# A change to a kernel

A Trainium2 kernel in raw Bass. Each change is traced through the code before it is run; then its result is given, and at the end why.

## The inputs

The reference program's inputs, by name, type and shape:

~~~text
x: float32 [8, 256, 128]
ctx_1024: float32 [8, 1601, 128]
mask_SxS2_fk0: float32 [256, 1601]
g_xattn: float32 [1]
g_ffn: float32 [1]
L0_xattn_Wq: float32 [128, 128]
L0_xattn_bq: float32 [128]
L0_xattn_Wk: float32 [128, 128]
L0_xattn_bk: float32 [128]
L0_xattn_Wv: float32 [128, 128]
L0_xattn_bv: float32 [128]
L0_xattn_Wo: float32 [128, 128]
L0_xattn_bo: float32 [128]
L0_ffn_W_fc: float32 [512, 128]
L0_ffn_b_fc: float32 [512]
L0_ffn_A_fc: float32 [16, 128]
L0_ffn_B_fc: float32 [512, 16]
L0_ffn_W_proj: float32 [128, 512]
L0_ffn_b_proj: float32 [128]
L0_ffn_A_proj: float32 [16, 512]
L0_ffn_B_proj: float32 [128, 16]
~~~

## The kernel

This version passes the check below. Parts that the changes do not touch are left out, as marked.

~~~python
import concourse.bass as bass
from concourse import mybir
from contextlib import ExitStack
def flamingo_block(nc, io):
    fp32, bf16, i32 = mybir.dt.float32, mybir.dt.bfloat16, mybir.dt.int32
    ALU = mybir.AluOpType
    ACT = mybir.ActivationFunctionType
    AX = mybir.AxisListType
    B, S, D = io["x"].shape
    KEYS = io["ctx_1024"].shape[1]
    F = io["L0_ffn_W_fc"].shape[0]
    RANK = io["L0_ffn_A_fc"].shape[0]
    P = 128
    NH, HD = 16, D // 16
    HG = 4
    G = NH // HG
    QT = S // P
    KT = -(-KEYS // P)
    TAIL = KEYS - (KT - 1) * P
    BANK = 512
    HALF = (KEYS + 1) // 2
    PARTS = 3
# ... lines 23 to 25 left out
    TR = TERMS * HD
    XR = 2 * PARTS
    KR = XR + TR
    FC = F // P
# ... lines 30 to 32 left out
    PLAIN_TOP = 1024.0
    EPS = 1e-5
    QMAX = 127.0
# ... lines 36 to 41 stand in the diff
    def settled(eng, sem_, value):
        eng.wait_ge(sem_, value)
        eng.sem_inc(passed, 1)
    def cuts(width):
        return [(a, min(a + BANK, width)) for a in range(0, width, BANK)]
    with ExitStack() as ctx:
        def sb(name, shape, dt):
            return ctx.enter_context(nc.sbuf_tensor(name, shape, dt))
        def sem(name):
            return ctx.enter_context(nc.semaphore(name))
        ps = ctx.enter_context(nc.psum_tensor("ps", [P, 8, BANK], fp32))
# ... lines 53 to 66 stand in the diff
        b_qk = sb("b_qk", [P, 3], fp32)
        bv_all = sb("bv_all", [P, D], fp32)
        w_o = sb("w_o", [P, G, D], fp32)
# ... lines 70 to 78 stand in the diff
        rng = sb("rng", [P, 4], fp32)
        stat_t = sb("stat_t", [PARTS, 1], fp32)
        stat_d = sb("stat_d", [PARTS, PARTS], fp32)
# ... lines 82 to 84 left out
        half_neg = sb("half_neg", [P, B * QT], fp32)
# ... lines 86 to 91 left out
        mx_res = sb("mx_res", [P, 2, HG * QT], fp32)
        mx_bf = sb("mx_bf", [P, 2, HG * QT, PARTS], bf16)
        w_fcT = sb("w_fcT", [P, F], fp32)
# ... lines 95 to 108 stand in the diff
        k_full = pt_flat[:, 0:2 * KEYS].rearrange("p (b k) -> p b k", b=2)
        qn = ot_flat[:, 0:TOK].rearrange("p (t d) -> p t d", d=D)
        qc = ot_flat[:, TOK:2 * TOK].rearrange("p (t d) -> p t d", d=D)
# ... lines 112 to 118 left out
        mT_res = k_op[:, m_off + 2 * KT * S:m_off + 4 * KT * S].bitcast(fp32)
        mask0 = v_in[:, :, :].rearrange("p t d -> p (t d)")[:, 0:KEYS]
        m0_off = m_off + 4 * KT * S
# ... lines 122 to 127 stand in the diff
        wf_b = v_op[:, 3, 0:4, :, :].rearrange("p t h c -> p (t h c)")
        wf_r = v_in[:, 0:4, :].rearrange("p t d -> p (t d)")
        wp_r = v_in[:, 4:8, :].rearrange("p t d -> p (t d)")
        inv_s = sb("inv_s", [P, 4], fp32)
        a_fc = sb("a_fc", [RANK, D], fp32)
        bl_fc = sb("bl_fc", [P, FC, RANK], fp32)
        a_pj = v_op[0:RANK, 0, 4:8, :, :].rearrange("p t h c -> p (t h c)")
# ... lines 135 to 146 stand in the diff
        passed = sem("passed")
        x_loaded = sem("x_loaded")
        proj_loaded = sem("proj_loaded")
        mask_loaded = sem("mask_loaded")
        ffn_loaded = sem("ffn_loaded")
        wo_loaded = sem("wo_loaded")
        consts = sem("consts")
# ... lines 154 to 160 left out
        xnT_sb = sem("xnT_sb")
# ... lines 162 to 166 left out
        mT_ps = sem("mT_ps")
        mT_sb = sem("mT_sb")
        mT_split = sem("mT_split")
# ... lines 170 to 176 stand in the diff
        stat_bc = sem("stat_bc")
        flag_ready = sem("flag_ready")
        wq_ready = sem("wq_ready")
# ... lines 180 to 182 left out
        weff_sb = sem("weff_sb")
        v_op_set = sem("v_op_set")
        ctx_loaded = [sem(f"ctx_loaded{p}") for p in range(2)]
        kv_stored = [sem(f"kv_stored{p}") for p in range(2)]
        ctxT_ps = sem("ctxT_ps")
# ... lines 188 to 191 left out
        v_ev = sem("v_ev")
        k_split = sem("k_split")
        kq_loaded = [sem(f"kq_loaded{g}") for g in range(G)]
        v_loaded = sem("v_loaded")
        v_op_ready = sem("v_op_ready")
# ... lines 197 to 202 left out
        s2_ready = sem("s2_ready")
        exp_done = sem("exp_done")
        pv_done = sem("pv_done")
# ... lines 206 to 217 stand in the diff
        h_sb = sem("h_sb")
        out_ps = sem("out_ps")
        out_ready = sem("out_ready")
        out_stored = [sem(f"out_stored{p}") for p in range(2)]
        block = ctx.enter_context(nc.Block())
        TT = (KT + 3) // 4
        CH = cuts(KEYS)
# ... lines 225 to 227 left out
        def _(sp):
            sp.dma_start(x_sb[:, :, :], io["x"].rearrange("b (t p) d -> p (b t) d", p=P)).then_inc(x_loaded, 16)
# ... lines 230 to 233 left out
            sp.dma_start(bv_all[:, :], io["L0_xattn_bv"].rearrange("(a d) -> a d", a=1).to_broadcast([P, D])).then_inc(proj_loaded, 16)
            sp.dma_start(mask_q[:, :, :], io["mask_SxS2_fk0"].rearrange("(t p) k -> p t k", p=P)).then_inc(mask_loaded, 16)
            sp.dma_start(mask0[:, :], io["mask_SxS2_fk0"][0:1, :].to_broadcast([P, KEYS])).then_inc(mask_loaded, 16)
            sp.wait_ge(wq_ready, 1)
            for j in range(HG):
                sp.dma_start(w_o[32 * j:32 * j + HD, :, :],
                             io["L0_xattn_Wo"].rearrange("(g j d) n -> j d g n", g=G, j=HG)[j]).then_inc(wo_loaded, 16)
            sp.dma_start(w_o[HD:HD + 1, 0, :], io["L0_xattn_bo"].rearrange("(a d) -> a d", a=1)).then_inc(wo_loaded, 16)
            sp.wait_ge(m0_split, 1)
            for a in range(PARTS):
                sp.dma_start(ext[PARTS + a:PARTS + a + 1, :], m0_hi[0:1, a * KEYS:(a + 1) * KEYS]).then_inc(ext_in, 16)
# ... lines 245 to 249 left out
            def load_ctx(b, p):
                full = (KT - 1) * P
                sp.dma_start(ctx_in[:, p, 0:KT - 1, :],
                             io["ctx_1024"][b, 0:full, :].rearrange("(t p) d -> p t d", p=P)).then_inc(ctx_loaded[p], 16)
                sp.dma_start(ctx_in[0:TAIL, p, KT - 1, :], io["ctx_1024"][b, full:KEYS, :]).then_inc(ctx_loaded[p], 16)
            def store_kv(b, p):
                for a in range(PARTS):
# ... lines 257 to 280 stand in the diff
                    sp.dma_start(kv_k[XR + HD * r0:XR + HD * (r0 + np_), g, :, :],
                                 k_scr[b, h0:h0 + HG, 0:np_, :, :].rearrange("h a d k -> (a d) h k")).then_inc(kq_loaded[g], 16)
                src = q_scr[h0:h0 + HG, :, :, bass.ds(b * S, S)].rearrange("h t d s -> (t d) h s")
                sp.dma_start(q1_op[XR:KR, g, :, :], src).then_inc(kq_loaded[g], 16)
                sp.dma_start(q2_op[XR:KR, g, :].rearrange("r (h s) -> r h s", h=HG), src).then_inc(kq_loaded[g], 16)
# ... lines 286 to 306 stand in the diff
        @block.gpsimd
        def _(pool):
            n = [0]
            def link(ins):
                n[0] += 1
                ins.then_inc(pool_chain, 1)
                pool.wait_ge(pool_chain, n[0])
# ... lines 314 to 317 left out
            nc.gpsimd.tensor_copy(identb[:, :], ident[:, :]).then_inc(consts, 1)
            link(nc.gpsimd.memset(sel[:, :], 0.0))
            nc.gpsimd.affine_select(out=sel[:, :].rearrange("p (j r) -> p j r", j=HG), in_=sel[:, :].rearrange("p (j r) -> p j r", j=HG),
                                    compare_op=ALU.not_equal, fill=1.0, base=-HD,
                                    pattern=[[-32, HG], [0, 32]], channel_multiplier=1).then_inc(consts, 1)
            link(nc.gpsimd.memset(ones_m[:, :], 0.0))
# ... lines 324 to 330 stand in the diff
            nc.gpsimd.tensor_tensor(ln_rstd[:, :], ln_var[:, :], half_neg[:, :], ALU.pow).then_inc(rstd_ready, 1)
            for t0, t1 in ((0, KT - 1), (KT - 1, KT)):
                rows = P if t0 == 0 else TAIL
# ... lines 334 to 337 left out
                link(nc.gpsimd.tensor_copy(maskT[0:rows, t0:t1, 0, :], full))
                link(nc.gpsimd.tensor_tensor(res, full, maskT[0:rows, t0:t1, 0, :], ALU.subtract))
# ... lines 340 to 346 stand in the diff
            def spread_v(b, g):
                src = v_in[:, :, HD * HG * g:HD * HG * (g + 1)].rearrange("p t (h d) -> p t h d", h=HG)
                nc.gpsimd.tensor_copy(v_op[:, g, 0:KT - 1, :, 0:HD], src[:, 0:KT - 1])
                nc.gpsimd.tensor_copy(v_op[0:TAIL, g, KT - 1, :, 0:HD], src[0:TAIL, KT - 1]).then_inc(v_op_ready, 1)
            def split_max(u, par):
                settled(pool, mx_ready, u + 1)
                nc.gpsimd.tensor_copy(mx_bf[:, par, :, 0], mx_neg[:, par, :]).then_inc(mx_split, 1)
                pool.wait_ge(mx_split, 4 * u + 1)
                nc.gpsimd.tensor_tensor(mx_res[:, par, :], mx_neg[:, par, :], mx_bf[:, par, :, 0], ALU.subtract).then_inc(mx_split, 1)
                settled(pool, mx_split, 4 * u + 2)
# ... lines 357 to 363 stand in the diff
                split_max(nxt, (g + 1) % 2)
                if g == G - 1:
# ... lines 366 to 371 left out
            with pool.Fori(0, B - 1) as i:
                for g in range(G):
# ... lines 374 to 387 stand in the diff
            act.dma_start(wp_in, io["L0_ffn_W_proj"]).then_inc(ffn_loaded, 16)
            act.dma_start(gates[:, 0:1], io["g_xattn"].rearrange("(a d) -> a d", a=1).to_broadcast([P, 1])).then_inc(ffn_loaded, 16)
            act.dma_start(gates[:, 1:2], io["g_ffn"].rearrange("(a d) -> a d", a=1).to_broadcast([P, 1])).then_inc(ffn_loaded, 16)
# ... lines 391 to 396 left out
            act.dma_start(b_pj[:, :], io["L0_ffn_b_proj"].rearrange("(a d) -> a d", a=1).to_broadcast([P, D])).then_inc(ffn_loaded, 16)
            act.wait_ge(ffn_loaded, 160)
            act.activation(tgates[:, :], gates[:, :], ACT.Tanh).then_inc(act_chain, 1)
# ... lines 400 to 402 left out
            nc.scalar.mul(blT_pj[:, :], bank(6)[0:RANK, 0:D], 2.0).then_inc(lora_sb, 1)
            for c in range(4):
                act.wait_ge(xnT_ps, c + 1)
                act.activation(xnT[:, c * BANK:(c + 1) * BANK], bank(c), ACT.Copy).then_inc(xnT_sb, 1)
# ... lines 407 to 414 left out
            for t in range(KT):
                r = key_rows(t)
                act.wait_ge(mT_ps, t + 1)
                act.activation(mT_full[0:r, t * S:(t + 1) * S], bank(4 + t % 2)[0:r, 0:S], ACT.Copy).then_inc(mT_sb, 1)
            act.wait_ge(weff_ps, 1)
            act.activation(w_fcT[:, :], bank(6), ACT.Copy).then_inc(weff_sb, 1)
            act.wait_ge(weff_ps, 2)
            act.activation(w_pjT[:, :, :].rearrange("p c d -> p (c d)"), bank(7), ACT.Copy).then_inc(weff_sb, 1)
# ... lines 423 to 425 left out
            with act.Fori(0, B // 2) as i:
                for p in range(2):
                    b = 2 * i + p
                    def take_ctx(c):
                        m = TT * b + c
                        lo, hi = CH[c]
                        act.wait_ge(v_ps, m + 1)
                        act.wait_ge(ctxT_ps, m + 1)
                        act.activation(ctxT[:, p, lo:hi], bank(c % 2)[:, 0:hi - lo], ACT.Copy).then_inc(ctxT_sb, 1)
                    def take_k(c):
                        m = TT * b + c
                        lo, hi = CH[c]
                        act.wait_ge(k_ps, m + 1)
                        act.activation(k_full[:, p, lo:hi], bank(2 + c % 2)[:, 0:hi - lo], ACT.Identity, bias=b_qk[:, 1:2])
                        act.activation(k_pool[:, p, 0, lo:hi], bank(2 + c % 2)[:, 0:hi - lo], ACT.Identity, bias=b_qk[:, 1:2]).then_inc(k_ev, 1)
                    act.wait_ge(k_split, b + 1)
                    act.wait_ge(kv_stored[p], 80 * (i + 1))
# ... lines 443 to 447 left out
            def take_max(u, g):
                act.wait_ge(mxT_ps, u + 1)
                act.activation(q2_op[0:PARTS, g, :], bank(6 + g % 2)[:, :].bitcast(bf16)[0:PARTS, :], ACT.Copy).then_inc(mxT_sb, 1)
            def unit(i, g, last):
                for t in range(KT):
                    step = KT * (G * i + g) + t
                    r = key_rows(t)
                    slot = (KT * g + t) % 4
                    for h in range(2):
# ... lines 457 to 459 left out
                        act.activation(pt[0:r, slot, h * BANK:(h + 1) * BANK], bank(4 + h)[0:r, :], ACT.Exp).then_inc(exp_done, 1)
# ... lines 461 to 463 left out
            with act.Fori(0, B - 1) as i:
                for g in range(G):
# ... lines 466 to 472 stand in the diff
                    act.wait_ge(xT2_ps, b + 1)
                    act.activation(x_nT[:, p, :], bank(3)[:, 0:S], ACT.Copy).then_inc(xT2_sb, 1)
                    for c in range(FC):
                        if c % 2 == 0:
                            act.wait_ge(h_ps, FC // 2 * b + c // 2 + 1)
# ... lines 478 to 480 left out
        def _(dve):
            n = [0]
            def link(ins):
                n[0] += 1
                ins.then_inc(dve_chain, 1)
# ... lines 486 to 492 stand in the diff
            dve.wait_ge(x_loaded, 16)
            link(nc.vector.reduce_sum(ln_sum[:, :], x_sb[:, :, :], AX.X))
            link(nc.vector.tensor_scalar(ln_mean[:, :], ln_sum[:, :], 1.0 / D, None, ALU.mult))
            link(nc.vector.tensor_tensor(qc[:, :, :], x_sb[:, :, :], bc(ln_mean[:, :]), ALU.subtract))
            link(nc.vector.tensor_tensor(qsq[:, :, :], qc[:, :, :], qc[:, :, :], ALU.mult))
            nc.vector.reduce_sum(ln_var[:, :], qsq[:, :, :], AX.X).then_inc(ln_ready, 1)
# ... lines 499 to 502 left out
            nc.vector.tensor_tensor(qn[:, :, :], qc[:, :, :], bc(ln_rstd[:, :]), ALU.mult).then_inc(xn_ready, 1)
# ... lines 504 to 506 left out
            nc.vector.tensor_tensor(m0_hi[0:1, 2 * KEYS:3 * KEYS], m0_res[0:1, :], m0_hi[0:1, KEYS:2 * KEYS], ALU.subtract).then_inc(m0_split, 1)
# ... lines 508 to 518 left out
            nc.vector.tensor_reduce(stat[:, 1:2], wp_in, AX.X, ALU.max, apply_absolute_value=True).then_inc(stat_ready, 1)
            dve.wait_ge(stat_ps, 1)
            link(nc.vector.reduce_max(stat_t[:, :], bank(5)[0:PARTS, 0:P], AX.X))
            nc.vector.tensor_scalar(stat_d[:, :], ident[0:PARTS, 0:PARTS], stat_t[:, 0:1], None, ALU.mult).then_inc(stat_diag, 1)
# ... lines 523 to 540 left out
            nc.vector.tensor_tensor(q_bf[:, 2, :], q_res[:, :], q_bf[:, 1, :], ALU.subtract).then_inc(q_split, 1)
            dve.wait_ge(ext_in, 48)
            dve.wait_ge(consts, 7)
            nc.vector.tensor_scalar(extf[:, :], ext[:, :], plain[0:XR, 0:1], None, ALU.mult).then_inc(ext_flag, 1)
# ... lines 545 to 548 left out
            with dve.Fori(0, B // 2) as i:
                for p in range(2):
                    b = 2 * i + p
                    dve.wait_ge(kv_stored[p], 80 * (i + 1))
                    for c in range(TT):
                        dve.wait_ge(v_ps, TT * b + c + 1 + 8)
                        tiles = min(4, KT - 4 * c)
                        rows = P if tiles == 4 else TAIL
                        nc.vector.tensor_tensor(v_out[0:rows, p, 4 * c:4 * c + tiles, :],
                                                bank(4 + c % 2)[0:rows, 0:tiles * D].rearrange("p (t d) -> p t d", d=D),
                                                bv_all[0:rows, :].unsqueeze(1).to_broadcast([rows, tiles, D]),
                                                ALU.add).then_inc(v_ev, 1)
                    dve.wait_ge(k_ev, TT * (b + 1) + 2)
                    nc.vector.tensor_tensor(k_res[:, :], k_full[:, p, :], k_pool[:, p, 0, :], ALU.subtract).then_inc(ksub, 1)
                    dve.wait_ge(ksub, 2 * b + 1)
                    nc.vector.tensor_copy(k_pool[:, p, 1, :], k_res[:, :]).then_inc(ksub, 1)
                    dve.wait_ge(ksub, 2 * b + 2)
                    nc.vector.tensor_tensor(k_pool[:, p, 2, :], k_res[:, :], k_pool[:, p, 1, :], ALU.subtract).then_inc(k_split, 1)
            def chunk(i, g, c):
                u = G * i + g
                qh, half = c // 2, c % 2
                lo = half * HALF
# ... lines 571 to 574 left out
                nc.vector.tensor_tensor_reduce(out=two[:, 0:width], in0=two[:, 0:width],
                                               in1=mask_q[:, qh % QT, lo:lo + width], scale=1.0, scalar=-3.4e38,
                                               op0=ALU.add, op1=ALU.max,
                                               accum_out=mx_part[:, g % 2, qh, half:half + 1]).then_inc(s1_done, 1)
                if c == CHUNKS - 1:
# ... lines 580 to 595 stand in the diff
                chunk(0, 1, c)
            with dve.Fori(0, B - 1) as i:
                for g in range(G):
# ... lines 599 to 639 stand in the diff
                for t in range(QT):
                    dve.wait_ge(out_ps, QT * b + t + 1)
                    nc.vector.scalar_tensor_tensor(out=out_sb[:, p, t, :], in0=bank(6 + t)[:, 0:D],
                                                   scalar=tgates[:, 1:2], in1=x_res[:, p, t, :],
# ... lines 644 to 650 stand in the diff
            pe.wait_ge(consts, 7)
            pe.wait_ge(ffn_loaded, 160)
            for c in range(FC):
                m = nc.tensor.transpose(bank(7)[0:RANK, c * P:(c + 1) * P], bl_fc[:, c, :], ident[:, :])
            m.then_inc(lora_ps, 1)
            nc.tensor.transpose(bank(6)[0:RANK, 0:P], bl_pj[:, :], ident[:, :]).then_inc(lora_ps, 1)
# ... lines 657 to 662 left out
            for c in range(4):
                pe.wait_ge(xnT_sb, c + 1)
                nc.tensor.matmul(bank(c), w_qkv[:, 0, :], xnT[:, c * BANK:(c + 1) * BANK], start=True, stop=True).then_inc(q_ps, 1)
# ... lines 666 to 675 left out
            nc.tensor.transpose(bank(5)[0:PARTS, 0:P], stat[:, :], ident[:, :]).then_inc(stat_ps, 1)
            pe.wait_ge(stat_diag, 1)
            nc.tensor.matmul(bank(5)[:, 0:PARTS], ones_f[:, :], stat_d[:, :], start=True, stop=True).then_inc(stat_ps, 1)
# ... lines 679 to 694 left out
            with pe.Fori(0, B // 2) as i:
                for p in range(2):
                    b = 2 * i + p
                    def turn(c):
                        pe.wait_ge(ctxT_sb, TT * b + c + 1)
# ... lines 700 to 702 left out
                        m.then_inc(ctxT_ps, 1)
                    def project(c):
                        n_ = TT * b + c
                        lo, hi = CH[c]
                        pe.wait_ge(ctxT_sb, n_ + 1 + 2)
                        pe.wait_ge(k_ev, n_ + 1)
                        nc.tensor.matmul(bank(2 + c % 2)[:, 0:hi - lo], w_qkv[:, 1, :], ctxT[:, p, lo:hi],
                                         start=True, stop=True).then_inc(k_ps, 1)
                        pe.wait_ge(v_ev, n_ + 1)
# ... lines 712 to 716 left out
                    pe.wait_ge(ctx_loaded[p], 32 * (i + 1))
# ... lines 718 to 723 left out
            def chunk(i, g, c):
                u = G * i + g
                slot = g % G
                qh, half = c // 2, c % 2
                h, qt = qh // QT, qh % QT
                lo = half * HALF
                width = min(HALF, KEYS - lo)
# ... lines 731 to 745 stand in the diff
                m.then_inc(mxT_ps, 1)
            def sweep2(i, g, t, arm):
                slot = g % G
# ... lines 749 to 752 left out
                for k in range(2):
# ... lines 754 to 756 left out
                    if arm == "general":
                        for a in range(PARTS):
                            nc.tensor.matmul(out.rearrange("p (h s) -> p h s", h=2), identb[0:r, 0:r],
# ... lines 760 to 766 stand in the diff
                        m = nc.tensor.matmul(out, ones_m[:, 0:r], q2_op[:, slot, 2 * k * S:(2 * k + 2) * S],
                                             start=False, stop=True)
                    m.then_inc(s2_ready, 1)
            def multiply_v(i, g, t):
                step = KT * (G * i + g) + t
                r = key_rows(t)
                if t == 0:
                    pe.wait_ge(v_op_ready, G * i + g + 1)
                pe.wait_ge(exp_done, 2 * step + 2)
                for h in range(HG):
                    m = nc.tensor.matmul(bank(6 + g % 2)[32 * h:32 * h + 32, 0:S], v_op[0:r, g, t, h, :],
# ... lines 778 to 783 stand in the diff
                    if t + 1 < KT:
# ... lines 785 to 792 stand in the diff
                            chunk(i, ahead, c % CHUNKS)
                    multiply_v(i, g, t)
            def either(body):
                with pe.If(general != 0):
# ... lines 797 to 828 stand in the diff
                    m = nc.tensor.matmul(bank(4 + c // 2)[:, (c % 2) * S:(c % 2 + 1) * S], w_fcT[:, c * P:(c + 1) * P],
                                         x_nT[:, p, :], start=True, stop=True)
                    if c % 2:
                        m.then_inc(h_ps, 1)
                for t in range(QT):
                    for c in range(FC):
                        pe.wait_ge(h_sb, FC * b + c + 1)
                        m = nc.tensor.matmul(bank(6 + t)[:, 0:D], hT[:, p, c, t * P:(t + 1) * P], w_pjT[:, c, :],
                                             start=(c == 0), stop=(c == FC - 1))
# ... lines 838 to 844 stand in the diff
        'L0_ffn_B_fc', 'L0_ffn_W_proj', 'L0_ffn_b_proj', 'L0_ffn_A_proj', 'L0_ffn_B_proj']
def kernel(**inputs):
# ... lines 847 to 852 left out
    for name in _INS:
        a = _np.ascontiguousarray(inputs[name])
        arrays[f"in_{name}"] = a
        io[name] = nc.dram_tensor(f"in_{name}", a.shape, _mybir.dt.from_np(a.dtype), kind="ExternalInput").ap()
    shape = arrays["in_x"].shape
    io["out"] = nc.dram_tensor("out_0", shape, _mybir.dt.float32, kind="ExternalOutput").ap()
# ... lines 859 to 861 left out
~~~

## The check

Each version is built for the chip and then run in the instruction-level simulator with its race detector on. The run must end, and the outputs must be finite and agree with the reference within bounds. A version can fail by a data race, a semaphore race, a deadlock, NaN or inf, wrong values, a read of memory that it has not written, or a refusal by the build. The simulator fills memory that was never written with NaN and refuses most reads of bytes that still belong to an earlier tile. The race detector takes semaphore waits and drains, with what follows from them, as order. Queue order serves between TensorE's matmuls and transposes, except in the row-tile case below; on another engine it does not order a compute instruction's write after an earlier compute instruction's read, whatever the distance. It also counts as data races, when nothing orders them, two engines on one PSUM bank and 32-partition quadrant, reads included; two matmuls from different row tiles of one tiling mode into one bank and quadrant; and two Pool instructions in which different Q7 cores both read or both write the same 16 partitions, the cores being counted from each operand's start partition. A wait on an engine's compute instruction covers its earlier compute instructions. Most reads of SBUF or PSUM bytes last written under another tensor's name are refused, padding included.

## Change 1, to the kernel above

~~~diff
--- before.py
+++ after.py
@@ -36,6 +36,8 @@
     MAGIC = 1.5 * 2.0 ** 23
     CHUNKS = 2 * QT * HG
     LEAD = 5
+    R_STEP, INV_STEP, Y_STEP = 2, 3, 7
+    LN_STEPS = (0, 2, 4, 6, 8, 12)
     MX_STEP = 10
     def key_rows(t):
         return P if t < KT - 1 else TAIL
@@ -53,14 +55,15 @@
         def bank(n):
             return ps[:, n, :]
         k_op = sb("k_op", [P, G * HG * KEYS], bf16)
-        q1_op = sb("q1_op", [KR, G, HG, S], bf16)
-        q2_op = sb("q2_op", [KR, G, HG * S], bf16)
+        q1_op = sb("q1_op", [P, G, HG, S], bf16)
+        q2_op = sb("q2_op", [P, G, HG * S], bf16)
         v_in = sb("v_in", [P, KT, D], fp32)
         v_op = sb("v_op", [P, G, KT, HG, 32], fp32)
         mask_q = sb("mask_q", [P, QT, KEYS], fp32)
         maskT = sb("maskT", [P, KT, PARTS, S], bf16)
-        x_sb = sb("x_sb", [P, B * QT, D], fp32)
-        ot = sb("ot", [P, B * G, S], fp32)
+        x_all = sb("x_all", [P, QT + B * QT, D], fp32)
+        x_sb = x_all[:, QT:, :]
+        work = sb("work", [P, B * G * S], fp32)
         pt = sb("pt", [P, 4, HG * S], fp32)
         junk = sb("junk", [P, HALF], fp32)
         w_qkv = sb("w_qkv", [P, 3, D], fp32)
@@ -70,9 +73,8 @@
         sel = sb("sel", [P, P], fp32)
         ident = sb("ident", [P, P], fp32)
         identb = sb("identb", [P, P], bf16)
-        ones_m = sb("ones_m", [KR, P], bf16)
+        ones_m = sb("ones_m", [P, P], bf16)
         ones_f = sb("ones_f", [PARTS, P], fp32)
-        ext = sb("ext", [XR, KEYS], bf16)
         gates = sb("gates", [P, 2], fp32)
         tgates = sb("tgates", [P, 2], fp32)
         stat = sb("stat", [P, PARTS], fp32)
@@ -95,14 +97,17 @@
         w_pjT = sb("w_pjT", [P, FC, D], fp32)
         b_fc = sb("b_fc", [P, FC], fp32)
         b_pj = sb("b_pj", [P, D], fp32)
-        l_sum = sb("l_sum", [P, 2, QT], fp32)
-        l_rstd = sb("l_rstd", [P, 2, QT], fp32)
+        l_sum = sb("l_sum", [P, QT], fp32)
+        l_mean = sb("l_mean", [P, QT], fp32)
+        l_var = sb("l_var", [P, QT], fp32)
+        l_rstd = sb("l_rstd", [P, QT], fp32)
         kv_k = k_op[:, :].rearrange("p (g h k) -> p g h k", g=G, h=HG)
-        k_pool = k_op[:, 0:2 * PARTS * KEYS].rearrange("p (b a k) -> p b a k", b=2, a=PARTS)
-        off = 2 * PARTS * KEYS + (2 * PARTS * KEYS) % 2
-        v_out = k_op[:, off:off + 4 * KT * D].bitcast(fp32).rearrange("p (b t d) -> p b t d", b=2, t=KT)
-        k_res = k_op[:, off + 4 * KT * D:off + 4 * KT * D + 2 * KEYS].bitcast(fp32)
-        ot_flat = ot[:, :, :].rearrange("p u s -> p (u s)")
+        off = 2 * HG * KEYS
+        k_pool = k_op[:, off:off + 2 * PARTS * KEYS].rearrange("p (b a k) -> p b a k", b=2, a=PARTS)
+        v_flat = v_op[:, :, :, :, :].rearrange("p g t h c -> p (g t h c)")
+        v_out = v_flat[:, 0:2 * KT * D].rearrange("p (b t d) -> p b t d", b=2, t=KT)
+        k_res = v_flat[:, 2 * KT * D:2 * KT * D + KEYS]
+        ot_flat = work[:, :]
         ctx_in = ot_flat[:, 0:2 * KT * D].rearrange("p (b t d) -> p b t d", b=2, t=KT)
         ctxT = ot_flat[:, 2 * KT * D:2 * KT * D + 2 * KEYS].rearrange("p (b k) -> p b k", b=2)
         pt_flat = pt[:, :, :].rearrange("p n s -> p (n s)")
@@ -122,6 +127,7 @@
         m0_hi = k_op[:, m0_off:m0_off + PARTS * KEYS]
         m0_res = q_res[:, 0:KEYS]
         extf = junk[:, :].bitcast(bf16)[0:XR, 0:KEYS]
+        ext = v_op[0:XR, 2, 4:KT, :, :].rearrange("p t h c -> p (t h c)").bitcast(bf16)[:, 0:KEYS]
         wf_in = v_op[:, 0, 0:4, :, :].rearrange("p t h c -> p (t h c)")
         wp_in = v_op[:, 1, 0:4, :, :].rearrange("p t h c -> p (t h c)")
         wf_a = v_op[:, 2, 0:4, :, :].rearrange("p t h c -> p (t h c)")
@@ -135,12 +141,19 @@
         bl_pj = sb("bl_pj", [P, RANK], fp32)
         blT_fc = v_op[0:RANK, 1, 4:8, :, :].rearrange("p t h c -> p (t h c)")
         blT_pj = sb("blT_pj", [RANK, D], fp32)
-        v_flat = v_op[:, :, :, :, :].rearrange("p g t h c -> p (g t h c)")
-        x_mid, x_res, x_c, x_n, out_sb = [
-            v_flat[:, k * 2 * QT * D:(k + 1) * 2 * QT * D].rearrange("p (b t d) -> p b t d", b=2, t=QT) for k in range(5)]
-        x_nT = v_flat[:, 10 * QT * D:12 * QT * D].rearrange("p (b s) -> p b s", b=2)
-        otn = pt_flat[:, 0:2 * G * S].rearrange("p (b g s) -> p b g s", b=2, g=G)
-        hT = pt_flat[:, 2 * G * S:2 * G * S + 2 * FC * S].rearrange("p (b c s) -> p b c s", b=2, c=FC)
+        out_sb = v_flat[:, 0:2 * QT * D].rearrange("p (b t d) -> p b t d", b=2, t=QT)
+        x_nT = v_flat[:, 2 * QT * D:4 * QT * D].rearrange("p (b s) -> p b s", b=2)
+        x_nS = v_flat[:, 4 * QT * D:6 * QT * D].rearrange("p (b t d) -> p b t d", b=2, t=QT)
+        x_res = v_flat[:, 6 * QT * D:8 * QT * D].rearrange("p (b t d) -> p b t d", b=2, t=QT)
+        hT = pt_flat[:, 0:2 * FC * S].rearrange("p (b c s) -> p b c s", b=2, c=FC)
+        o_raw = work[:, 0:2 * S].rearrange("p (b s) -> p b s", b=2)
+        o_inv = work[:, 2 * S:3 * S]
+        otn = work[:, 3 * S:3 * S + G * S].rearrange("p (g s) -> p g s", g=G)
+        w0 = 7 * S
+        x_c = work[:, w0:w0 + QT * D].rearrange("p (t d) -> p t d", t=QT)
+        x_q = work[:, w0 + QT * D:w0 + 2 * QT * D].rearrange("p (t d) -> p t d", t=QT)
+        w1 = w0 + 2 * QT * D
+        x_n = work[:, w1:w1 + (1 + B) * QT * D].rearrange("p (t d) -> p t d", d=D)
         k_scr = nc.dram_tensor("k_scr", [B, NH, PARTS, HD, KEYS], bf16, kind="Internal").ap()
         q_scr = nc.dram_tensor("q_scr", [NH, TERMS, HD, B * S], bf16, kind="Internal").ap()
         v_scr = nc.dram_tensor("v_scr", [B, KT, P, D], fp32, kind="Internal").ap()
@@ -170,7 +183,7 @@
         m0_split = sem("m0_split")
         ext_in = sem("ext_in")
         ext_flag = sem("ext_flag")
-        ext_out = sem("ext_out")
+        ext_out = [sem(f"ext_out{g}") for g in range(G)]
         stat_ready = sem("stat_ready")
         stat_ps = sem("stat_ps")
         stat_diag = sem("stat_diag")
@@ -206,12 +219,16 @@
         o_done = sem("o_done")
         r_ps = sem("r_ps")
         r_inv = sem("r_inv")
-        otn_sb = sem("otn_sb")
+        o_norm = sem("o_norm")
         y_ps = sem("y_ps")
         mid_ready = sem("mid_ready")
-        mid_sum = sem("mid_sum")
-        mid_rstd = sem("mid_rstd")
+        ln2 = sem("ln2")
+        var2 = sem("var2")
+        rstd2 = sem("rstd2")
         xn2_ready = sem("xn2_ready")
+        work_set = sem("work_set")
+        stage_ready = sem("stage_ready")
+        zeroed = [sem(f"zeroed{g}") for g in range(G)]
         xT2_ps = sem("xT2_ps")
         xT2_sb = sem("xT2_sb")
         h_ps = sem("h_ps")
@@ -257,24 +274,29 @@
                     sp.dma_start(k_scr[b, :, a, :, :], k_pool[:, p, a, :]).then_inc(kv_stored[p], 16)
                 sp.dma_start(v_scr[b, 0:KT - 1, :, :].rearrange("t p d -> p t d"), v_out[:, p, 0:KT - 1, :]).then_inc(kv_stored[p], 16)
                 sp.dma_start(v_scr[b, KT - 1, 0:TAIL, :], v_out[0:TAIL, p, KT - 1, :]).then_inc(kv_stored[p], 16)
-            sp.wait_ge(xnT_sb, 4)
             sp.wait_ge(q_ps, 4)
             load_ctx(0, 0)
             load_ctx(1, 1)
-            with sp.Fori(0, B // 2) as i:
+            def zero_rows(g):
+                sp.dma_start(kv_k[KR:P, g, :, :], zeros_src).then_inc(zeroed[g], 16)
+            zeros_src = q1_op[KR:P, :, :, :].rearrange("r g h s -> r (g h s)")[:, 0:KEYS].unsqueeze(1).to_broadcast([P - KR, HG, KEYS])
+            sp.wait_ge(ext_flag, 1)
+            def first_rows(g):
+                sp.dma_start(kv_k[0:XR, g, :, :], extf[:, :].unsqueeze(1).to_broadcast([XR, HG, KEYS])).then_inc(ext_out[g], 16)
+            for g in range(2):
+                zero_rows(g)
+                first_rows(g)
+            def leave(b, p):
+                settled(sp, k_split, b + 1 + 2)
+                settled(sp, v_ev, TT * (b + 1) + 2)
+                store_kv(b, p)
+            with sp.Fori(0, B // 2 - 1) as i:
                 for p in range(2):
-                    sp.wait_ge(k_split, 2 * i + p + 1 + 2)
-                    sp.wait_ge(v_ev, TT * (2 * i + p + 1) + 2)
-                    store_kv(2 * i + p, p)
-                    sp.wait_ge(ctxT_ps, TT * (2 * i + p + 1))
-                    nxt = (2 * i + p + 2) % B
-                    load_ctx(nxt, p)
+                    settled(sp, ctxT_ps, TT * (2 * i + p + 1))
+                    load_ctx(2 * i + p + 2, p)
+                    leave(2 * i + p, p)
             for p in range(2):
-                sp.wait_ge(kv_stored[p], 80 * (B // 2 + 1))
-                sp.wait_ge(ctx_loaded[p], 32 * (B // 2 + 1))
-            sp.wait_ge(ext_flag, 1)
-            for g in range(G):
-                sp.dma_start(kv_k[0:XR, g, :, :], extf[:, :].unsqueeze(1).to_broadcast([XR, HG, KEYS])).then_inc(ext_out, 16)
+                leave(B - 2 + p, p)
             def load_unit(b, g):
                 h0 = HG * g
                 for r0, np_ in ((0, 3), (3, 2), (5, 1)):
@@ -286,21 +308,28 @@
             def load_v(b):
                 sp.dma_start(v_in[:, 0:KT - 1, :], v_scr[b, 0:KT - 1, :, :].rearrange("t p d -> p t d")).then_inc(v_loaded, 16)
                 sp.dma_start(v_in[0:TAIL, KT - 1, :], v_scr[b, KT - 1, 0:TAIL, :]).then_inc(v_loaded, 16)
+            sp.wait_ge(kv_stored[0], 80 * 2)
+            load_unit(0, 0)
+            load_unit(0, 1)
             load_v(0)
-            for g in range(G):
+            for p in range(2):
+                sp.wait_ge(kv_stored[p], 80 * (B // 2 + 1))
+            for g in range(2, G):
+                zero_rows(g)
+                first_rows(g)
                 load_unit(0, g)
             with sp.Fori(1, B) as i:
                 for g in range(G):
                     if g == 0:
-                        sp.wait_ge(v_op_ready, G * i)
+                        settled(sp, v_op_ready, G * i)
                         load_v(i)
-                    sp.wait_ge(o_done, G * i + g + 1)
+                    settled(sp, o_done, G * i + g + 1)
                     load_unit(i, g)
             def store_out(b, p):
                 sp.dma_start(io["out"][b].rearrange("(t p) d -> p t d", p=P), out_sb[:, p, :, :]).then_inc(out_stored[p], 16)
             with sp.Fori(0, B // 2) as i:
                 for p in range(2):
-                    sp.wait_ge(out_ready, QT * (2 * i + p + 1))
+                    settled(sp, out_ready, QT * (2 * i + p + 1))
                     store_out(2 * i + p, p)
             for p in range(2):
                 sp.wait_ge(out_stored[p], 16 * (B // 2 + 1))
@@ -324,7 +353,8 @@
             nc.gpsimd.memset(ones_m[0:PARTS, :], 1.0).then_inc(consts, 1)
             nc.gpsimd.memset(ones_f[:, :], 1.0).then_inc(consts, 1)
             nc.gpsimd.memset(ext[:, :], 1.0).then_inc(consts, 1)
-            nc.gpsimd.memset(q1_op[0:XR, :, :, :], 0.0).then_inc(consts, 1)
+            nc.gpsimd.memset(q1_op[:, :, :, :], 0.0).then_inc(consts, 1)
+            link(nc.gpsimd.memset(q2_op[:, :, :], 0.0))
             nc.gpsimd.memset(q2_op[0:XR, :, :], 1.0).then_inc(consts, 1)
             pool.wait_ge(ln_ready, 1)
             link(nc.gpsimd.tensor_scalar(ln_var[:, :], ln_var[:, :], 1.0 / D, EPS, ALU.mult, ALU.add))
@@ -340,7 +370,10 @@
                 nc.gpsimd.tensor_copy(maskT[0:rows, t0:t1, 1, :], res).then_inc(mT_split, 1)
                 pool.wait_ge(mT_split, 1 if t0 == 0 else 3)
                 nc.gpsimd.tensor_tensor(maskT[0:rows, t0:t1, 2, :], res, maskT[0:rows, t0:t1, 1, :], ALU.subtract).then_inc(mT_split, 1)
-            pool.wait_ge(weff_sb, 2)
+            for p in range(2):
+                pool.wait_ge(kv_stored[p], 80 * (B // 2 + 1))
+            nc.gpsimd.memset(x_all[:, 0:QT, :], 0.0).then_inc(work_set, 1)
+            nc.gpsimd.memset(work[:, 0:7 * S], 1.0).then_inc(work_set, 1)
             link(nc.gpsimd.memset(v_op[:, :, :, :, :], 0.0))
             nc.gpsimd.memset(v_op[:, :, :, :, HD:HD + 1], 1.0).then_inc(v_op_set, 1)
             pool.wait_ge(v_op_set, 1)
@@ -357,7 +390,20 @@
                 nc.gpsimd.tensor_copy(mx_bf[:, par, :, 1], mx_res[:, par, :]).then_inc(mx_split, 1)
                 pool.wait_ge(mx_split, 4 * u + 3)
                 nc.gpsimd.tensor_tensor(mx_bf[:, par, :, 2], mx_res[:, par, :], mx_bf[:, par, :, 1], ALU.subtract).then_inc(mx_split, 1)
+            def rstd(n_):
+                settled(pool, var2, n_ + 1)
+                nc.gpsimd.tensor_scalar(l_var[:, :], l_sum[:, :], 1.0 / D, EPS, ALU.mult, ALU.add).then_inc(rstd2, 1)
+                pool.wait_ge(rstd2, 2 * n_ + 1)
+                nc.gpsimd.tensor_tensor(l_rstd[:, :], l_var[:, :], half_neg[:, 0:QT], ALU.pow).then_inc(rstd2, 1)
             def unit(i, g, last):
+                u = G * i + g
+                slot = (g - 1) % G
+                if g == 1:
+                    pool.wait_ge(mid_ready, i + 1 + 1)
+                pool.wait_ge(r_inv, u + 1 + 1)
+                nc.gpsimd.tensor_tensor(otn[:, slot, :], o_raw[:, slot % 2, :], o_inv, ALU.mult).then_inc(o_norm, 1)
+                if g == 1:
+                    rstd(i)
                 if last and g == G - 1:
                     return
                 nxt = G * i + g + 1
@@ -374,14 +420,9 @@
                     unit(i, g, False)
             for g in range(G):
                 unit(B - 1, g, True)
-            def rstd(b, p):
-                settled(pool, mid_sum, b + 1)
-                nc.gpsimd.tensor_scalar(l_sum[:, p, :], l_sum[:, p, :], 1.0 / D, EPS, ALU.mult, ALU.add).then_inc(mid_rstd, 1)
-                pool.wait_ge(mid_rstd, 2 * b + 1)
-                nc.gpsimd.tensor_tensor(l_rstd[:, p, :], l_sum[:, p, :], half_neg[:, 0:QT], ALU.pow).then_inc(mid_rstd, 1)
-            with pool.Fori(0, B // 2) as i:
-                for p in range(2):
-                    rstd(2 * i + p, p)
+            pool.wait_ge(r_inv, B * G + 1 + 1)
+            nc.gpsimd.tensor_tensor(otn[:, G - 1, :], o_raw[:, (G - 1) % 2, :], o_inv, ALU.mult).then_inc(o_norm, 1)
+            rstd(B)
         @block.scalar
         def _(act):
             act.dma_start(wf_in.rearrange("p (c d) -> p c d", c=FC), io["L0_ffn_W_fc"].rearrange("(c p) d -> p c d", p=P)).then_inc(ffn_loaded, 16)
@@ -466,7 +507,7 @@
                     unit(i, g, False)
             for g in range(G):
                 unit(B - 1, g, True)
-            act.wait_ge(o_done, B * G + 4)
+            act.wait_ge(xn2_ready, B + 1 + 1)
             with act.Fori(0, B // 2) as i:
                 for p in range(2):
                     b = 2 * i + p
@@ -486,7 +527,8 @@
                 dve.wait_ge(dve_chain, n[0])
             nc.vector.memset(w_o[:, :, :], 0.0).then_inc(wq_ready, 1)
             for s_, d_ in ((ctxT_sb, 2), (k_ev, 2), (v_ps, 8), (v_ev, 2), (k_split, 2), (pv_done, 4), (o_done, 4),
-                           (kv_stored[0], 80), (kv_stored[1], 80), (out_stored[0], 16), (out_stored[1], 16), (otn_sb, 1)):
+                           (kv_stored[0], 80), (kv_stored[1], 80), (out_stored[0], 16), (out_stored[1], 16),
+                           (r_inv, 1), (o_norm, 1), (mid_ready, 1), (xn2_ready, 1)):
                 dve.sem_inc(s_, d_)
             def bc(ap):
                 return ap.unsqueeze(2).to_broadcast([P, B * QT, D])
@@ -580,16 +622,54 @@
                     dve.wait_ge(s1_done, pos + 1)
                     nc.vector.tensor_reduce(mx_neg[:, g % 2, :], mx_part[:, g % 2, :, :], AX.X, ALU.max,
                                             negate=True).then_inc(mx_ready, 1)
+            def invert(u, par):
+                dve.wait_ge(o_norm, u + 1)
+                dve.wait_ge(r_ps, u + 1)
+                nc.vector.reciprocal(o_inv, bank(6 + par)[:, S:2 * S]).then_inc(r_inv, 1)
+            def tiles(ap, n_):
+                return ap[:, QT * n_:QT * (n_ + 1), :] if isinstance(n_, int) else ap[:, bass.ds(QT * n_, QT), :]
+            def take_y(n_):
+                dve.wait_ge(y_ps, n_ + 1)
+                nc.vector.scalar_tensor_tensor(out=tiles(x_all, n_), in0=bank(7)[:, 0:QT * D].rearrange("p (t d) -> p t d", t=QT),
+                                               scalar=tgates[:, 0:1], in1=tiles(x_all, n_),
+                                               op0=ALU.mult, op1=ALU.add).then_inc(mid_ready, 1)
+            def norm_step(n_, k):
+                xm = tiles(x_all, n_)
+                if k == 0:
+                    settled(dve, mid_ready, n_ + 1 + 1)
+                    nc.vector.reduce_sum(l_mean[:, :], xm, AX.X).then_inc(ln2, 1)
+                elif k == 1:
+                    dve.wait_ge(ln2, 4 * n_ + 1)
+                    nc.vector.tensor_scalar(l_mean[:, :], l_mean[:, :], 1.0 / D, None, ALU.mult).then_inc(ln2, 1)
+                elif k == 2:
+                    dve.wait_ge(ln2, 4 * n_ + 2)
+                    nc.vector.tensor_tensor(x_c, xm, l_mean[:, :].unsqueeze(2).to_broadcast([P, QT, D]), ALU.subtract).then_inc(ln2, 1)
+                elif k == 3:
+                    dve.wait_ge(ln2, 4 * n_ + 3)
+                    nc.vector.tensor_tensor(x_q, x_c, x_c, ALU.mult).then_inc(ln2, 1)
+                elif k == 4:
+                    dve.wait_ge(ln2, 4 * n_ + 4)
+                    nc.vector.reduce_sum(l_sum[:, :], x_q, AX.X).then_inc(var2, 1)
+                else:
+                    dve.wait_ge(rstd2, 2 * n_ + 2)
+                    nc.vector.tensor_tensor(tiles(x_n, n_), x_c, l_rstd[:, :].unsqueeze(2).to_broadcast([P, QT, D]),
+                                            ALU.mult).then_inc(xn2_ready, 1)
             def unit(i, g, last):
+                u = G * i + g
                 for t in range(KT):
                     for c in range(chunk_pos(t + LEAD), chunk_pos(t + 1 + LEAD)):
                         ahead = g + 1 + c // CHUNKS
                         if not (last and ahead >= G):
                             chunk(i, ahead, c % CHUNKS)
-                u = G * i + g
+                    if t == INV_STEP:
+                        invert(u, (g - 1) % 2)
+                    if g == 0 and t == Y_STEP + 1:
+                        take_y(i)
+                    if g == 1 and t in LN_STEPS:
+                        norm_step(i, LN_STEPS.index(t))
                 dve.wait_ge(pv_done, KT * (u + 1) + 4)
-                nc.vector.tensor_copy(ot[:, bass.ds(u, 1), :] if not last else ot[:, u:u + 1, :],
-                                      bank(6 + g % 2)[:, 0:S].unsqueeze(1)).then_inc(o_done, 1)
+                dve.wait_ge(o_norm, u + 1)
+                nc.vector.tensor_copy(o_raw[:, g % 2, :], bank(6 + g % 2)[:, 0:S]).then_inc(o_done, 1)
             for c in range(CHUNKS):
                 chunk(0, 0, c)
             for c in range(chunk_pos(LEAD)):
@@ -599,41 +679,17 @@
                     unit(i, g, False)
             for g in range(G):
                 unit(B - 1, g, True)
-            e1 = sem("e1")
+            invert(B * G, 1)
+            take_y(B)
+            for k in range(len(LN_STEPS)):
+                norm_step(B, k)
             e2 = sem("e2")
-            dve.wait_ge(o_done, B * G + 4)
-            def attend(b, p):
-                for k in range(2):
-                    dve.wait_ge(r_ps, 2 * b + k + 1)
-                    inv = junk[:, 0:BANK]
-                    dve.wait_ge(otn_sb, 2 * b + k + 1)
-                    nc.vector.reciprocal(inv, bank(k)).then_inc(r_inv, 1)
-                    dve.wait_ge(r_inv, 2 * b + k + 1)
-                    nc.vector.tensor_tensor(otn[:, p, 2 * k:2 * k + 2, :],
-                                            ot[:, bass.ds(G * b + 2 * k, 2), :],
-                                            inv.rearrange("p (g s) -> p g s", g=2), ALU.mult).then_inc(otn_sb, 1)
-                dve.wait_ge(y_ps, b + 1)
-                nc.vector.scalar_tensor_tensor(out=x_mid[:, p, :, :], in0=bank(2)[:, 0:QT * D].rearrange("p (t d) -> p t d", t=QT),
-                                               scalar=tgates[:, 0:1], in1=x_sb[:, bass.ds(QT * b, QT), :],
-                                               op0=ALU.mult, op1=ALU.add).then_inc(mid_ready, 1)
-                dve.wait_ge(mid_ready, b + 1)
-                nc.vector.reduce_sum(l_sum[:, p, :], x_mid[:, p, :, :], AX.X).then_inc(e1, 1)
-                dve.wait_ge(e1, 4 * b + 1)
-                nc.vector.tensor_scalar(l_sum[:, p, :], l_sum[:, p, :], 1.0 / D, None, ALU.mult).then_inc(e1, 1)
-                dve.wait_ge(e1, 4 * b + 2)
-                nc.vector.tensor_tensor(x_c[:, p, :, :], x_mid[:, p, :, :],
-                                        l_sum[:, p, :].unsqueeze(2).to_broadcast([P, QT, D]), ALU.subtract).then_inc(e1, 1)
-                dve.wait_ge(e1, 4 * b + 3)
-                nc.vector.tensor_tensor(x_n[:, p, :, :], x_c[:, p, :, :], x_c[:, p, :, :], ALU.mult).then_inc(e1, 1)
-                dve.wait_ge(e1, 4 * b + 4)
-                nc.vector.reduce_sum(l_sum[:, p, :], x_n[:, p, :, :], AX.X).then_inc(mid_sum, 1)
+            def stage(b, p):
+                nc.vector.tensor_copy(x_nS[:, p, :, :], tiles(x_n, b + 1)).then_inc(stage_ready, 1)
                 nc.vector.scalar_tensor_tensor(out=x_res[:, p, :, :],
                                                in0=b_pj[:, :].unsqueeze(1).to_broadcast([P, QT, D]),
-                                               scalar=tgates[:, 1:2], in1=x_mid[:, p, :, :],
+                                               scalar=tgates[:, 1:2], in1=tiles(x_all, b + 1),
                                                op0=ALU.mult, op1=ALU.add).then_inc(e2, 1)
-                dve.wait_ge(mid_rstd, 2 * b + 2)
-                nc.vector.tensor_tensor(x_n[:, p, :, :], x_c[:, p, :, :],
-                                        l_rstd[:, p, :].unsqueeze(2).to_broadcast([P, QT, D]), ALU.mult).then_inc(xn2_ready, 1)
             def finish(b, p, i):
                 dve.wait_ge(e2, b + 1)
                 dve.wait_ge(out_stored[p], 16 * (i + 1))
@@ -644,7 +700,7 @@
                                                    op0=ALU.mult, op1=ALU.add).then_inc(out_ready, 1)
             with dve.Fori(0, B // 2) as i:
                 for p in range(2):
-                    attend(2 * i + p, p)
+                    stage(2 * i + p, p)
                     finish(2 * i + p, p, i)
         @block.tensor
         def _(pe):
@@ -731,15 +787,19 @@
                 pos = CHUNKS * u + c
                 if c == 0:
                     pe.wait_ge(kq_loaded[slot], 80 * (i + g // G + 1))
+                    pe.wait_ge(ext_out[slot], 16)
+                    pe.wait_ge(zeroed[slot], 16)
                 if not (isinstance(i, int) and pos < 2):
                     pe.wait_ge(s1_done, pos - 1)
                 for k, (a, z) in enumerate(cuts(width)):
                     m = nc.tensor.matmul(ps[:, 2 * half + k, 0:z - a], q1_op[:, slot, h, qt * P:(qt + 1) * P],
-                                         kv_k[0:KR, slot, h, lo + a:lo + z], start=True, stop=True)
+                                         kv_k[:, slot, h, lo + a:lo + z], start=True, stop=True)
                 m.then_inc(s1_ready, 1)
-            def turn_max(u, slot):
+            def turn_max(u, slot, batch):
                 pe.wait_ge(mx_split, 4 * (u + 1))
-                pe.wait_ge(o_done, u + 3)
+                pe.wait_ge(r_inv, u + 1)
+                if slot == 1:
+                    pe.wait_ge(mid_ready, batch + 1 + 1)
                 rows = bank(6 + slot % 2)[:, :].bitcast(bf16)
                 for j in range(HG * QT):
                     m = nc.tensor.transpose(rows[0:PARTS, j * P:(j + 1) * P], mx_bf[:, slot % 2, j, :], identb[:, :])
@@ -760,7 +820,7 @@
                                              maskT[0:r, t, a, :].unsqueeze(1).to_broadcast([r, 2, S]),
                                              start=(a == 0), stop=False)
                     for h in range(2 * k, 2 * k + 2):
-                        m = nc.tensor.matmul(out[:, (h % 2) * S:(h % 2 + 1) * S], kv_k[0:KR, slot, h, t * P:t * P + r],
+                        m = nc.tensor.matmul(out[:, (h % 2) * S:(h % 2 + 1) * S], kv_k[:, slot, h, t * P:t * P + r],
                                              q2_op[:, slot, h * S:(h + 1) * S],
                                              start=(arm != "general"), stop=(arm != "general"))
                     if arm == "general":
@@ -778,6 +838,16 @@
                                          pt[0:r, (KT * g + t) % 4, h * S:(h + 1) * S],
                                          start=(t == 0), stop=(t == KT - 1))
                 m.then_inc(pv_done, 1)
+            def spread_sums(u, par):
+                pe.wait_ge(o_done, u + 4)
+                nc.tensor.matmul(bank(6 + par)[:, S:2 * S], sel[:, :], o_raw[:, par, :], start=True, stop=True).then_inc(r_ps, 1)
+            def project_o(n_):
+                pe.wait_ge(o_norm, G * n_ + 1 + 1)
+                for t in range(QT):
+                    for g in range(G):
+                        m = nc.tensor.matmul(bank(7)[:, t * D:(t + 1) * D], otn[:, g, t * P:(t + 1) * P], w_o[:, g, :],
+                                             start=(g == 0), stop=(g == G - 1))
+                m.then_inc(y_ps, 1)
             def unit(i, g, last, arm):
                 for t in range(KT):
                     final = last and g == G - 1
@@ -785,8 +855,12 @@
                         sweep2(i, g, t + 1, arm)
                     elif not final:
                         sweep2(i, g + 1, 0, arm)
+                    if t == R_STEP:
+                        spread_sums(G * i + g, (g - 1) % 2)
+                    if g == 0 and t == Y_STEP:
+                        project_o(i)
                     if t == MX_STEP and not final:
-                        turn_max(G * i + g + 1, (g + 1) % G)
+                        turn_max(G * i + g + 1, (g + 1) % G, i)
                     for c in range(chunk_pos(t + LEAD), chunk_pos(t + 1 + LEAD)):
                         ahead = g + 1 + c // CHUNKS
                         if not (last and ahead >= G):
@@ -797,32 +871,24 @@
                     body("general")
                 with pe.Else():
                     body("plain")
-            pe.wait_ge(ext_out, 64)
+            pe.wait_ge(wo_loaded, 80)
+            pe.wait_ge(work_set, 2)
             for c in range(CHUNKS):
                 chunk(0, 0, c)
             for c in range(chunk_pos(LEAD)):
                 chunk(0, 1, c)
-            turn_max(0, 0)
+            turn_max(0, 0, 0)
             either(lambda arm: sweep2(0, 0, 0, arm))
             with pe.Fori(0, B - 1) as i:
                 either(lambda arm: [unit(i, g, False, arm) for g in range(G)])
             either(lambda arm: [unit(B - 1, g, True, arm) for g in range(G)])
-            pe.wait_ge(o_done, B * G + 4)
-            pe.wait_ge(wo_loaded, 80)
-            def attend(b, p):
-                for k in range(2):
-                    nc.tensor.matmul(bank(k).rearrange("p (g s) -> p g s", g=2), sel[:, :], ot[:, bass.ds(G * b + 2 * k, 2), :],
-                                     start=True, stop=True).then_inc(r_ps, 1)
-                pe.wait_ge(otn_sb, 2 * b + 2 + 1)
+            spread_sums(B * G, 1)
+            pe.wait_ge(r_inv, B * G + 1 + 1)
+            project_o(B)
+            def ffn(b, p):
+                pe.wait_ge(stage_ready, b + 1)
                 for t in range(QT):
-                    for g in range(G):
-                        m = nc.tensor.matmul(bank(2)[:, t * D:(t + 1) * D], otn[:, p, g, t * P:(t + 1) * P], w_o[:, g, :],
-                                             start=(g == 0), stop=(g == G - 1))
-                m.then_inc(y_ps, 1)
-            def ffn(b, p):
-                pe.wait_ge(xn2_ready, b + 1)
-                for t in range(QT):
-                    m = nc.tensor.transpose(bank(3)[:, t * P:(t + 1) * P], x_n[:, p, t, :], ident[:, :])
+                    m = nc.tensor.transpose(bank(3)[:, t * P:(t + 1) * P], x_nS[:, p, t, :], ident[:, :])
                 m.then_inc(xT2_ps, 1)
                 pe.wait_ge(xT2_sb, b + 1)
                 for c in range(FC):
@@ -838,7 +904,6 @@
                     m.then_inc(out_ps, 1)
             with pe.Fori(0, B // 2) as i:
                 for p in range(2):
-                    attend(2 * i + p, p)
                     ffn(2 * i + p, p)
 _INS = ['x', 'ctx_1024', 'mask_SxS2_fk0', 'g_xattn', 'g_ffn', 'L0_xattn_Wq', 'L0_xattn_bq', 'L0_xattn_Wk', 'L0_xattn_bk',
         'L0_xattn_Wv', 'L0_xattn_bv', 'L0_xattn_Wo', 'L0_xattn_bo', 'L0_ffn_W_fc', 'L0_ffn_b_fc', 'L0_ffn_A_fc',
~~~

### Trace

1. The hunks in order.
- Constants: R_STEP, INV_STEP, Y_STEP, LN_STEPS.
- Buffers: q1_op, q2_op and ones_m grow to 128 partitions. x_sb becomes a view of x_all and ot becomes work. ext moves into v_op group 2.
- Layout: k_pool moves to k_op offset 2·HG·KEYS. v_out and k_res move into v_op. The normalization tiles live in work.
- Semaphores: ext_out and zeroed per group, o_norm, ln2, var2, rstd2, work_set, stage_ready.
- SP: zero rows and first rows for g=0,1 come before the KV loop, load_unit(0,0..1) comes earlier, and ctx loads no longer wrap.
- Pool: new memsets, per-unit otn, rstd per batch.
- DVE and PE: attend is spread over the unit loop (banks 6 and 7), a short tail follows, and matmuls use K=128.

2. Sizes. Four xnT banks give B·S=2048, so with S=256, D=128, B is 8 and QT 2. MX_STEP=10, the step 12, and `rows = P if tiles == 4 else TAIL` fit KT=13, TT=4, KEYS near 1600. work has 8192 columns. x_n starts at 2304 and ends at 4608. ctx_in plus ctxT end near 6528. The SBUF total adds about 1 KiB for x_all and loses ext.

3. New 128-row operands. q1_op is zeroed whole. q2_op is zeroed by a linked memset before rows 0..5 become 1. ones_m is zeroed, then rows 0..2 are set. kv_k rows KR..127 come from `zero_rows`, whose source is q1_op rows KR..127. Seven increments reach consts, DVE waits 7 before ext_flag, and SP waits ext_flag. PE waits `ext_out[slot]` and `zeroed[slot]`, 16 each. Every row has a writer and a wait.

4. Does k_res overwrite ext while extf is computed from it? k_res is v_flat from 3328, group 2, so it covers ext. Both accesses are on DVE. The first k_res write waits k_ev ≥ 6, so ACT has taken k chunk 3. PE's project(2) waits v_ev ≥ 3, and with preset 2 that is the first v_out add, issued after extf. That add precedes k chunk 3, so the chain orders the extf read before the write.

5. v_out over groups 0 and 1 hits wf_in and wp_in. Its first add waits v_ps ≥ 9, a PE instruction behind the FFN weight matmuls. Pool's memset of v_op now waits for both kv_stored at 80·5, so v_out and k_res have been drained. The removed weff_sb wait is subsumed.

6. k_pool against m0_hi. If m_off is 3·TOK, m0_hi starts near 19456. Slot p=1 starts at 17611. ACT writes only part a=0, up to 19212. The later parts are DVE writes, after its own wait `ext_in, 48`.

7. Early `zero_rows` and `first_rows` for g=0,1 write k_op columns 0..12807, formerly holding q_bf and mT_full. Has the q store finished, and Pool's mask split? SP's printed wait is ext_flag. The SP lines before load_ctx, the DVE lines before ext_flag and the definition of m_off are left out. The deciding lines are absent, so this stays open as a risk.

8. load_unit(0,0) waits kv_stored[0] ≥ 160. Batch 2 could be stored only after DVE saw batch 0 stored, so later increments cannot stand in. Groups 2 and 3 overlap k_pool and wait for all stores. extf stays in junk, whose other printed user, `inv`, is removed.

9. Unit u=0. spread_sums waits o_done ≥ 4 (preset) and writes bank 7 columns 256..511 from o_raw[1], memset and covered by work_set 2. invert waits o_norm ≥ 1 and r_ps ≥ 1, then r_inv=2. Pool waits r_inv ≥ 2, multiplies, o_norm=2. project_o(0) waits 2 and writes bank 7, and multiply_v is in bank 6. take_y gives mid_ready=2. turn_max(1,1,0) waits r_inv ≥ 2 and mid_ready ≥ 2 before bank 7 is reused.

10. Middle unit u=5 (i=1, g=1). spread writes bank 6 after o_done ≥ 9, so the copy of unit 4 is done. Pool waits mid_ready ≥ 3, so project_o(1) has finished with otn, then writes slot 0. The closing copy to o_raw[1] waits o_norm ≥ 6, which covers unit 4's multiply, the last reader of o_raw[1]. o_inv is overwritten under the same count.

11. Deadlock? Pool in g=1 blocks in rstd until var2, given by DVE at t=8. It then splits the maxima, which PE awaits at t=10. PE's chunks through t=8 do not depend on that. DVE asks for rstd2 only at t=12. In g=3, the split precedes Pool's work for the next batch's V, so PE can finish the unit. The cycle does not close.

12. Layer norm hazards on DVE. Rewriting x_c for n+1 follows its reading in step 5 of n. Between them o_done goes to PE, r_ps returns, and DVE waits on it, which covers the earlier read. l_mean is covered by ln2, while l_sum and x_q are covered by rstd2. Tile n of x_all is batch n−1, and n=0 is the zeroed dummy.

13. Last trip. invert(32,1) needs o_norm ≥ 33: preset 1 plus 32 units. Pool then makes 34, which project_o(8) wants as 4·8+2. var2 reaches 9 and xn2_ready 10, equal to ACT's B+2.

14. Tail. stage(b) writes x_nS[p] and x_res[p]. finish(b−1) waited on out_ps of b−1. PE's ffn(b−1) had waited on stage_ready from stage(b−1), issued after finish(b−2). So the reads of x_res by finish(b−2) are covered. Banks 6 and 7 of ffn(b) are likewise behind stage_ready, which follows finish(b−1).

15. Weighing. No printed chain fails, and the counts balance at first, middle and last trips. The riskiest new access, as far as it can be closed, is k_res over ext, closed by project's `pe.wait_ge(v_ev, n_ + 1)`. The open risk is a data race of the early kv_k row DMAs with q_bf or mT_full. The forecast is a pass, with that race as the alternative.

Verdict before the run: it passes the check (chance of passing: 64 in 100).

### Result

The version passed the check.

## Why change 1 passed

A near version failed with a semaphore race:

~~~text
SemaphoreRace: SP (I-222) increments semaphore 176:zeroed from 32 to 48 and is not ordered after PE (I-2996)'s wait for it >= 32, which can be met by SP (I-86) (incremented it to 16), SP (I-88) (incremented it to 32) and also by SP (I-88) (incremented it to 32) and this update: on hardware the wait may pass after either.
~~~

From that version to this one (the hunks that bear on the fault; 2 others are left out):

~~~diff
--- before.py
+++ after.py
@@ -184,5 +184,5 @@
         ext_in = sem("ext_in")
         ext_flag = sem("ext_flag")
-        ext_out = sem("ext_out")
+        ext_out = [sem(f"ext_out{g}") for g in range(G)]
         stat_ready = sem("stat_ready")
         stat_ps = sem("stat_ps")
@@ -229,5 +229,5 @@
         work_set = sem("work_set")
         stage_ready = sem("stage_ready")
-        zeroed = sem("zeroed")
+        zeroed = [sem(f"zeroed{g}") for g in range(G)]
         xT2_ps = sem("xT2_ps")
         xT2_sb = sem("xT2_sb")
@@ -279,15 +279,15 @@
             load_ctx(1, 1)
             def zero_rows(g):
-                sp.dma_start(kv_k[KR:P, g, :, :], zeros_src).then_inc(zeroed, 16)
+                sp.dma_start(kv_k[KR:P, g, :, :], zeros_src).then_inc(zeroed[g], 16)
             zeros_src = q1_op[KR:P, :, :, :].rearrange("r g h s -> r (g h s)")[:, 0:KEYS].unsqueeze(1).to_broadcast([P - KR, HG, KEYS])
             sp.wait_ge(ext_flag, 1)
             def first_rows(g):
-                sp.dma_start(kv_k[0:XR, g, :, :], extf[:, :].unsqueeze(1).to_broadcast([XR, HG, KEYS])).then_inc(ext_out, 16)
+                sp.dma_start(kv_k[0:XR, g, :, :], extf[:, :].unsqueeze(1).to_broadcast([XR, HG, KEYS])).then_inc(ext_out[g], 16)
             for g in range(2):
                 zero_rows(g)
                 first_rows(g)
             def leave(b, p):
-                sp.wait_ge(k_split, b + 1 + 2)
-                sp.wait_ge(v_ev, TT * (b + 1) + 2)
+                settled(sp, k_split, b + 1 + 2)
+                settled(sp, v_ev, TT * (b + 1) + 2)
                 store_kv(b, p)
             with sp.Fori(0, B // 2 - 1) as i:
@@ -788,7 +788,6 @@
                 if c == 0:
                     pe.wait_ge(kq_loaded[slot], 80 * (i + g // G + 1))
-                    if slot == 2:
-                        pe.wait_ge(ext_out, 64)
-                        pe.wait_ge(zeroed, 64)
+                    pe.wait_ge(ext_out[slot], 16)
+                    pe.wait_ge(zeroed[slot], 16)
                 if not (isinstance(i, int) and pos < 2):
                     pe.wait_ge(s1_done, pos - 1)
@@ -873,6 +872,4 @@
                 with pe.Else():
                     body("plain")
-            pe.wait_ge(ext_out, 32)
-            pe.wait_ge(zeroed, 32)
             pe.wait_ge(wo_loaded, 80)
             pe.wait_ge(work_set, 2)
~~~

The easiest place to break was the semaphore that tells PE the zero rows of `kv_k` are in. `zero_rows(g)` runs for groups 0 and 1 before the KV loop and for groups 2 and 3 after the `kv_stored` waits, and SP itself never waits on `zeroed`.

In the near version all four DMAs added 16 to one semaphore, and PE ran `pe.wait_ge(zeroed, 32)` before its first chunk. The message names the third increment, "from 32 to 48": nothing orders it after PE's wait or after the increments which that wait counts, so that wait can be met by SP (I-86) with SP (I-88), and also by SP (I-88) with this update, SP (I-222). The message gives the rule. The Trainium skill's DMA page gives the reason on the chip: DMAs raise the count piecewise, and a later one's early completions can fill the count.

Here `zeroed = [sem(f"zeroed{g}") for g in range(G)]` gives each semaphore exactly one DMA. `pe.wait_ge(zeroed[slot], 16)` can be met only by that DMA complete, and later trips find the value unchanged at 16. `ext_out` had the same shape, with waits for 32 and then 64, and gets the same split; its failure is not shown. The near diff also turns `leave`'s waits into `settled`, which the message does not test. Whether the near version reads unlanded rows on a chip is not run.

The trace in hindsight. The forecast was right. Step 3 decided most: it quoted `zeroed[slot]` at 16 each and found a writer and a wait for every row. It did not ask whether the groups 2 and 3 DMAs could meet the wait meant for groups 0 and 1, the risk that the near version shows. Step 8 put that question to `kv_stored` only.

The counts hold: o_norm 33 and 34, var2 9, xn2_ready 10, `k_pool` slot 1 at 17611.

Steps 6 and 7 rest on a left-out `m_off`, and step 7 on left-out SP and DVE lines. Step 5's order behind the FFN weight matmuls also uses unprinted lines. The pass settles step 7's open race for the checker only.

To carry over. When one set of DMAs is split into an early and a late batch on a shared semaphore, check whether the late increments are ordered after the wait for the early count or after the early increments themselves; one semaphore per group with a single DMA, waited for in full, removes the question.
